# A change to a kernel

A Trainium2 kernel in raw Bass. Each change is traced through the code before it is run; then its result is given, and at the end why.

## The inputs

From the reference program:

~~~python
kernel_name = 'mk_seq_postln_d2_jaxref_r8_b3adc5'
~~~

The reference program's inputs, by name, type and shape:

~~~text
L0_attn_x: float32 [4, 1024, 128]
L0_attn_W_in: float32 [512, 128]
L0_attn_conv_w: float32 [256, 1, 4]
L0_attn_conv_b: float32 [256]
L0_attn_W_x: float32 [33, 256]
L0_attn_W_dt: float32 [256, 1]
L0_attn_b_dt: float32 [256]
L0_attn_A_log: float32 [256, 16]
L0_attn_D_param: float32 [256]
L0_attn_W_out: float32 [128, 256]
L0_ffn_gate_w: float32 [16, 128]
L0_ffn_w_gate_up: float32 [16, 128, 128]
L0_ffn_w_down: float32 [16, 64, 128]
L0_ffn_shared_w_gate: float32 [352, 128]
L0_ffn_shared_w_up: float32 [352, 128]
L0_ffn_shared_w_down: float32 [128, 352]
L0_ffn_shared_gate_w: float32 [1, 128]
L1_attn_W_ih: float32 [80, 128]
L1_attn_W_hh: float32 [80, 20]
L1_attn_b_ih: float32 [80]
L1_attn_b_hh: float32 [80]
L1_attn_W_mu: float32 [3, 20]
L1_attn_b_mu: float32 [3]
L1_attn_W_sig: float32 [1, 20]
L1_attn_b_sig: float32 [1]
L1_ffn_router_w: float32 [4, 128, 4]
L1_ffn_router_b: float32 [4, 4]
L1_ffn_ln_g: float32 [4, 4, 128]
L1_ffn_ln_b: float32 [4, 4, 128]
L1_ffn_w1: float32 [4, 4, 128, 512]
L1_ffn_b1: float32 [4, 4, 512]
L1_ffn_w2: float32 [4, 4, 512, 128]
L1_ffn_b2: float32 [4, 4, 128]
~~~

## The kernel

This version passes the check below. Parts that the changes do not touch are left out, as marked.

~~~python
from contextlib import ExitStack
import concourse.bass as bass
from concourse import mybir
F32 = mybir.dt.float32
BF16 = mybir.dt.bfloat16
ALU = mybir.AluOpType
ACT = mybir.ActivationFunctionType
P = 128
B, T, D = 4, 1024, 128
TAPS = 4
DI, S = 256, 16
NB = DI // P
HALF = 512
NH = T // HALF
CH = 128
NCH = T // CH
CT = B * CH
E0, F0, SH = 16, 64, 352
SB = -(-SH // P)
U0 = E0 * F0 // P + SB
PE_ = 20
L, E1, F1 = 4, 4, 512
FB = F1 // P
EPS = 1e-5
NEVER = -3.0e38
RING = 8
ROWS = 3
def program(nc, A, out):
    with ExitStack() as ctx:
        def sem(name):
            return ctx.enter_context(nc.semaphore(name))
        body(nc, A, ctx, sem, out)
def body(nc, A, ctx, sem, out):
    def sbuf(name, shape, dt=F32):
        return ctx.enter_context(nc.sbuf_tensor(name, shape, dt))
    def psum(name, shape, dt=F32):
        return ctx.enter_context(nc.psum_tensor(name, shape, dt))
    PAD = TAPS - 1
    NS = NB * S
# ... lines 40 to 45 left out
    b_dt = sbuf("b_dt", [P, NB])
    a_neg = sbuf("a_neg", [P, NB, S])
    d_par = sbuf("d_par", [P, NB])
    w_out = sbuf("w_out", [P, NB, P])
# ... lines 50 to 53 left out
    ssm = sbuf("ssm", [2 * S + 1, CT])
    delta = sbuf("delta", [P, NB, B, CH])
    du = sbuf("du", [P, NB, CT])
    y = sbuf("y", [P, NB, CT])
    weighed = sbuf("weighed", [P, 2, CT])
    t_abs, t_inc = y, weighed
    rows = sbuf("rows", [P, ROWS, 2, CT])
    decay = sbuf("decay", [P, RING, B, CH])
    drive = sbuf("drive", [P, 2, B, CH])
    state = sbuf("state", [P, 2, B, CH])
    kc = sbuf("kc", [P, NB, S, B])
    carry = sbuf("carry", [P, NB, S, B])
    rows_dram = nc.dram_tensor("rows_dram", [2, 2, S, CT], F32, kind="Internal").ap()
    comb0_dram = nc.dram_tensor("comb0_dram", [2, E0, CT], F32, kind="Internal").ap()
    comb1_dram = nc.dram_tensor("comb1_dram", [2, E1, CT], F32, kind="Internal").ap()
    w1_dram = nc.dram_tensor("w1_dram", [L * E1, P, F1], F32, kind="Internal").ap()
    ones = sbuf("ones", [P, 1])
    scratch = sbuf("scratch", [P, 1])
    mean_w = sbuf("mean_w", [P, P])
    minus_half = sbuf("minus_half", [P, B])
    w_router0 = sbuf("w_router0", [P, E0])
    w_gate = sbuf("w_gate", [P, U0, P])
# ... lines 76 to 150 left out
    result = sbuf("result", [P, CT])
    p_turn = [psum(f"p_turn{k}", [P, CT]) for k in range(2)]
    p_hid = psum("p_hid", [P, 2, CT])
    p_acc1 = psum("p_acc1", [P, CT])
    p_misc1 = psum("p_misc1", [P, CT])
    p_gate = psum("p_gate", [P, CT])
    p_up = psum("p_up", [P, CT])
    gate_bank = lambda i: p_turn[i % 2].rearrange("p (b t) -> p b t", b=B)
    acc0_bank = lambda q: p_turn[q % 2]
    class Norm:
        def __init__(self, name, misc, small, centred, square):
# ... lines 162 to 173 left out
            self.out_done = sem(name + "_out_done")
    n0 = Norm("n0", p_gate, p_up, hid0, silu)
    n1 = Norm("n1", p_misc1, p_acc1, mdrive, esig)
    m_loaded = sem("m_loaded")
    m_prep = sem("m_prep")
# ... lines 179 to 198 left out
    kc_done = sem("m_kc_done")
    y_begun = sem("m_y_begun")
    rows_loaded = [sem(f"m_rows_loaded{k}") for k in range(ROWS)]
    decay_done = sem("m_decay_done")
    driven = sem("m_driven")
    drive_done = sem("m_drive_done")
    scan_done = sem("m_scan_done")
    carried = sem("m_carried")
    weighed_done = sem("m_weighed_done")
    y_summed = sem("m_y_summed")
    gated = sem("m_gated")
# ... lines 210 to 292 left out
    NL = L + 1
    UN = E1 * FB
    tile = lambda t, j: t[:, j * P:(j + 1) * P]
    flat = lambda t: t.rearrange("p b t -> p (b t)")
    def norm_pe(nm, n, src, ready, extra=None, early=None):
        pe = nc.tensor
# ... lines 299 to 321 left out
    def norm_act(nm, n):
        yield
        nc.scalar.wait_ge(nm.centred_done, n + 1)
        nc.scalar.activation(nm.square[:, :], nm.centred[:, :], ACT.Square).then_inc(nm.square_done, 1)
        yield
        yield
        yield
        yield
# ... lines 330 to 344 left out
    def norm_pool(nm, n):
        yield
        yield
        nc.gpsimd.wait_ge(nm.var_taken, n + 1)
        nc.gpsimd.tensor_tensor(nm.rstd[:, :], nm.var[:, :], minus_half[:, :], ALU.pow).then_inc(nm.rstd_done, 1)
        yield
        yield
        yield
# ... lines 353 to 377 left out
        yield
        yield
        dve.wait_ge(s_tanh, n + 1)
        nc.vector.tensor_scalar(half[:, :, :], tanh_[:, :, :], share_of, share_of, ALU.mult, ALU.add)
        dve.wait_ge(s_step, n * 6 + 5)
        nc.vector.tensor_tensor(mask[:, :, :], left[:, :, 0:E], logit[:, :, 0:E], ALU.not_equal).then_inc(s_step, 1)
        dve.wait_ge(s_step, n * 6 + 6)
        nc.vector.tensor_tensor(comb[:, :, :], mask[:, :, :], half[:, :, :], ALU.mult).then_inc(s_comb, 1)
    def choose_act(n, arg, tanh_, s_arg, s_tanh):
        nc.scalar.wait_ge(s_arg, n + 1)
        nc.scalar.activation(tanh_[:, :, :], arg[:, :, :], ACT.Tanh).then_inc(s_tanh, 1)
    def layer0_pe(q):
        pe = nc.tensor
        if not isinstance(q, int) or q:
            pe.wait_ge(n0.out_done, 2 * q)
            pe.wait_ge(xt_ready, q)
        yield
        yield from norm_pe(n0, 2 * q, xm[:, :], (xm_done, q + 1))
        if isinstance(q, int) and q == 0:
            pe.wait_ge(loaded, 11 * 16)
        pe.wait_ge(n0.out_done, 2 * q + 1)
        for j in range(B):
            mm = nc.tensor.matmul(p_up[:, j * E0:(j + 1) * E0], tile(mid_x, j), w_router0[:, :], start=True, stop=True)
        mm.then_inc(logit_done, 1)
        yield
        nc.tensor.matmul(p_gate[:, :], w_share[:, :].to_broadcast([P, P]), mid_x[:, :], start=True, stop=True)\
            .then_inc(share_done, 1)
        for _ in range(3):
            yield
        pe.wait_ge(comb_done, q + 1)
        for j in range(B):
            mm = nc.tensor.transpose(p_up[0:E0, j * P:(j + 1) * P], comb0[:, j, :], ident[:, :])
        mm.then_inc(combT_done, 1)
        yield
        pe.wait_ge(combT_taken, q + 1)
        pe.wait_ge(share_tanh, q + 1)
        for u in range(U0):
            n = q * U0 + u
            if u:
                pe.wait_ge(act0_done, n)
            nc.tensor.matmul(p_gate[:, :], w_gate[:, u, :], mid_x[:, :], start=True, stop=True).then_inc(gate_done, 1)
            yield
            if u:
                pe.wait_ge(hid_done, n)
            nc.tensor.matmul(p_up[:, :], w_up[:, u, :], mid_x[:, :], start=True, stop=True).then_inc(up_done, 1)
            yield
            if u:
                pe.wait_ge(hidw_done, n)
                if u == 1 and q > 1:
                    pe.wait_ge(h_done, (q - 1) * CH)
                nc.tensor.matmul(acc0_bank(q)[:, :], w_down[:, u - 1, :], hid0w[:, (u - 1) % 2, :],
                                 start=(u == 1), stop=False).then_inc(down_done, 1)
            yield
        pe.wait_ge(hidw_done, (q + 1) * U0)
        nc.tensor.matmul(acc0_bank(q)[:, :], w_down[:, U0 - 1, :], hid0w[:, (U0 - 1) % 2, :],
                         start=False, stop=True).then_inc(down_done, 1)
        yield
        yield from norm_pe(n0, 2 * q + 1, res0[:, :], (n0.src_ready, q + 1))
        pe.wait_ge(n0.out_done, 2 * q + 2)
        for j in range(B):
            mm = nc.tensor.transpose(p_up[:, j * P:(j + 1) * P], tile(x2, j), ident[:, :])
        mm.then_inc(xt_done, 1)
        yield
        if q == 0:
            pe.wait_ge(loaded, 11 * 16)
        pe.wait_ge(n0.src_ready, q + 1)
        nc.tensor.matmul(gate_bank(q), w_ih[:, :], x2[:, :].rearrange("p (b t) -> p b t", b=B),
                         start=True, stop=False, skip_group_check=True).then_inc(in_gates, 1)
    def layer0_act(q):
        act = nc.scalar
        yield
        yield from norm_act(n0, 2 * q)
        yield
        act.wait_ge(share_done, q + 1)
        nc.scalar.activation(share[:, :], p_gate[:, :], ACT.Tanh, scale=0.5).then_inc(share_tanh, 1)
        yield
        choose_act(q, arg0, tanh0, arg_done, tanh_done)
        yield
        yield
        act.wait_ge(combT_done, q + 1)
        if q:
            act.wait_ge(comb_stored, 16 * q)
        nc.scalar.copy(combT0[:, :], p_up[0:E0, :]).then_inc(combT_taken, 1)
        yield
        for u in range(U0):
            n = q * U0 + u
            act.wait_ge(gate_done, n + 1)
            if u:
                act.wait_ge(act0_done, n)
            nc.scalar.activation(silu[:, :], p_gate[:, :], ACT.Tanh, scale=0.5).then_inc(silu_done, 1)
            for _ in range(3):
                yield
        yield
        yield from norm_act(n0, 2 * q + 1)
        act.wait_ge(xt_done, q + 1)
        if not isinstance(q, int) or q > 1:
            act.wait_ge(ss_done, q - 1)
        nc.scalar.copy(xtok[:, bass.ds(q, 1), :, :].rearrange("p o b d -> p (o b d)"), p_up[:, :]).then_inc(xt_ready, 1)
    def layer0_dve(q):
        dve = nc.vector
        yield
        yield from norm_dve(n0, 2 * q, xm[:, :], (xm_done, q + 1), mid_x[:, :])
        yield from choose_dve(q, E0, E0, p_up, None, logit0, left0, top0, mid0, arg0, half0, mask0, comb0, tanh0, 0.25,
                              logit_done, r_step, arg_done, tanh_done, comb_done)
        yield
# ... lines 483 to 485 left out
        def weigh(u):
            n = q * U0 + u
            if u > 1:
                dve.wait_ge(down_done, n - 1)
            dve.wait_ge(hid_done, n + 1)
            if u < E0 // 2:
                dve.wait_ge(rows0_loaded[u % 2], 32 * (q * (E0 // 4) + u // 2 + 1))
                weight = rows0[:, u % 2, :]
            else:
                dve.wait_ge(share_ready, q + 1)
                weight = share[:, :]
            nc.vector.tensor_tensor(hid0w[:, u % 2, :], hid0[:, :], weight, ALU.mult).then_inc(hidw_done, 1)
        for u in range(U0):
# ... lines 499 to 503 left out
            if u:
                dve.wait_ge(hidw_done, n)
            nc.vector.scalar_tensor_tensor(out=hid0[:, :], in0=silu[:, :], scalar=1.0, in1=p_gate[:, :],
                                           op0=ALU.add, op1=ALU.mult).then_inc(act0_done, 1)
            yield
            dve.wait_ge(act0_done, n + 1)
            dve.wait_ge(up_done, n + 1)
            nc.vector.tensor_tensor(hid0[:, :], hid0[:, :], p_up[:, :], ALU.mult).then_inc(hid_done, 1)
            yield
        weigh(U0 - 1)
        dve.wait_ge(down_done, (q + 1) * U0)
        if not isinstance(q, int) or q:
            dve.wait_ge(in_gates, q)
        nc.vector.tensor_tensor(res0[:, :], mid_x[:, :], acc0_bank(q)[:, :], ALU.add).then_inc(n0.src_ready, 1)
        yield
        yield from norm_dve(n0, 2 * q + 1, res0[:, :], (n0.src_ready, q + 1), x2[:, :])
    LAYER = UN + 7
    att_slots = lambda q: 17 + q + 1
    past = lambda q: q * (q + 1) // 2
    FOLD = 19 + 3 * U0
    def layer1_pe(q):
        pe = nc.tensor
        pe.wait_ge(h_done, (q + 1) * CH)
        if not isinstance(q, int) or q:
            pe.wait_ge(n1.out_done, q * NL)
        pe.wait_ge(dt_taken, min(q + 4, NCH) * NB)
# ... lines 530 to 536 left out
        for _ in range(4):
# ... lines 538 to 540 left out
        for i in range(q + 1):
# ... lines 542 to 549 left out
            for j in range(B):
                mm = nc.tensor.matmul(tile(p_acc1, j), tile(weights, j), xtok[:, i, j, :],
                                 start=(i == 0 and j == 0), stop=False, skip_group_check=True)
            mm.then_inc(ctx_part, 1)
            yield
        pe.wait_ge(ws_done, past(q + 1))
        for j in range(B):
            mm = nc.tensor.matmul(p_misc1[:, j:j + 1], tile(at_s[:, 1, :], j), ones[:, :], start=True, stop=True)
        mm.then_inc(ss_summed, 1)
        for _ in range(6):
            yield
        pe.wait_ge(nt_done, q + 1)
        for j in range(B):
            mm = nc.tensor.transpose(tile(p_misc1, j), ntok[:, j, :], ident[:, :])
        mm.then_inc(x3t_done, 1)
        yield
        def mean_of_two(n):
            pe.wait_ge(g_summed, n * E1 - 1)
            nc.tensor.matmul(p_misc1[:, :], mean_w[:, :], part[:, :], start=True, stop=False, skip_group_check=True)
            pe.wait_ge(g_weighted, n * E1)
            nc.tensor.matmul(p_misc1[:, :], mean_w[:, :], terms[:, (E1 - 1) % 2, :], start=False, stop=True,
                             skip_group_check=True).then_inc(n1.mean_done, 1)
        for l in range(L):
            n = q * L + l
            src = x3[:, :] if l == 0 else xl[:, l % 2, :]
            def logits():
                for j in range(B):
                    mm = nc.tensor.matmul(p_hid[:, 0, j * E1:(j + 1) * E1], tile(src, j),
                                          w_router1[:, l * E1:(l + 1) * E1], start=True, stop=True)
                mm.then_inc(g_logit, 1)
            ln = norm_pe(n1, q * NL + l, src, (n1.src_ready, q * NL + l + 1), logits, (lambda: mean_of_two(n)) if l else None)
            for s_ in range(5):
                next(ln)
                if s_ == 4:
                    pe.wait_ge(g_comb, n + 1)
                    for j in range(B):
# ... lines 586 to 589 left out
            for v in range(UN + 2):
# ... lines 591 to 599 left out
                if v >= 2:
# ... lines 601 to 603 left out
                    if f == 0:
                        pe.wait_ge(w2_loaded[e], 16 * (n + 1))
                    if f == 0 and e >= 2:
                        pe.wait_ge(g_weighted, n * E1 + e - 1)
                    nc.tensor.matmul((p_misc1, p_acc1)[e % 2][:, :], w2[:, e, f, :], hid1[:, w % 2, :],
                                     start=(f == 0), stop=(f == FB - 1)).then_inc(g_y, 1)
                yield
        yield from norm_pe(n1, q * NL + L, xl[:, L % 2, :], (n1.src_ready, (q + 1) * NL), None, lambda: mean_of_two((q + 1) * L))
    def layer1_act(q):
        act = nc.scalar
        for _ in range(3):
            yield
        act.wait_ge(mup_done, q * 4 + 4)
        nc.scalar.activation(esig[:, :], p_hid[:, 1, :], ACT.Exp, scale=-1.0).then_inc(esig_done, 1)
        for _ in range(4):
            yield
        for i in range(q + 1):
# ... lines 621 to 627 left out
            act.wait_ge(q_done, past(q) + i + 1)
            nc.scalar.activation(at_w[:, i % 2, :], at_q[:, :], ACT.Exp, scale=-1.0).then_inc(w_done, 1)
            yield
        for _ in range(9):
            yield
        act.wait_ge(x3t_done, q + 1)
        nc.scalar.copy(x3[:, :], p_misc1[:, :]).then_inc(n1.src_ready, 1)
        yield
        for l in range(L):
            n = q * L + l
            ln = norm_act(n1, q * NL + l)
            for s_ in range(5):
                next(ln)
                if s_ == 2:
                    choose_act(n, arg1, tanh1, g_arg, g_tanh)
                if s_ == 4:
                    act.wait_ge(g_combT, n + 1)
                    if n:
                        act.wait_ge(g_comb_stored, 16 * n)
                    nc.scalar.copy(combT1[:, :], p_hid[0:E1, 1, :]).then_inc(g_combT_taken, 1)
                    act.preload_act_table(ACT.Gelu)
                yield
            for v in range(UN + 2):
                if v < UN:
# ... lines 652 to 654 left out
                    nc.scalar.activation(hid1[:, v % 2, :], p_hid[:, v % 2, :], ACT.Gelu,
                                         bias=b1f[:, l * UN + v:l * UN + v + 1]).then_inc(g_gelu, 1)
                    if v == UN - 1 and l < L - 1 and q + 3 < NCH:
                        act.preload_act_table(ACT.Exp)
                yield
        yield from norm_act(n1, q * NL + L)
    def layer1_dve(q):
# ... lines 662 to 711 left out
        dve.wait_ge(ss_summed, q + 1)
        nc.vector.tensor_scalar(ss[:, :], p_misc1[:, 0:B], 1e-24, None, ALU.max).then_inc(ss_done, 1)
        yield
        yield
        dve.wait_ge(rn_done, q + 1)
        dve.wait_ge(xt_ready, q + 1)
        for j in range(B):
            mm = nc.vector.scalar_tensor_tensor(out=rtok[:, j, :], in0=tile(p_acc1, j), scalar=rnorm[:, j:j + 1],
                                                in1=xtok[:, bass.ds(q, 1), j, :].rearrange("p o d -> p (o d)"),
                                                op0=ALU.mult, op1=ALU.add)
# ... lines 722 to 743 left out
        for l in range(L):
# ... lines 745 to 747 left out
            ch = choose_dve(n, E1, 8, p_hid[:, 0, :], b_router1[:, l, :, :], logit1, left1, top1, mid1, arg1, half1, mask1, comb1, tanh1, 0.5,
                            g_logit, g_step, g_arg, g_tanh, g_comb)
            for s_ in range(5):
                next(ln)
                next(ch, None)
                yield
            def weigh(e):
                m = n * E1 + e
                dve.wait_ge(g_y, n * UN + (e + 1) * FB)
                dve.wait_ge(g_rows_loaded[e // 2], 16 * (n + 1))
                nc.vector.scalar_tensor_tensor(out=terms[:, e % 2, :], in0=(p_misc1, p_acc1)[e % 2][:, :],
                                               scalar=b2[:, l * E1 + e:l * E1 + e + 1], in1=comb_b[:, e, :],
                                               op0=ALU.add, op1=ALU.mult).then_inc(g_weighted, 1)
            def add(e):
# ... lines 762 to 766 left out
                first = part[:, :] if l == L - 1 else src
                if e == 0 and l == L - 1:
                    dve.wait_ge(g_x, q + 1)
                nc.vector.tensor_tensor(xl[:, (l + 1) % 2, :] if done else part[:, :], part[:, :] if e else first,
# ... lines 771 to 773 left out
            for v in range(UN + 2):
# ... lines 775 to 778 left out
                if v == UN + 1:
                    weigh(E1 - 1)
                    add(E1 - 1)
                if l == L - 1 and v == 4:
                    nc.vector.tensor_tensor(part[:, :], src, x3[:, :], ALU.add).then_inc(g_x, 1)
                yield
        if not isinstance(q, int) or q:
            dve.wait_ge(stored, q * 16)
        yield from norm_dve(n1, q * NL + L, xl[:, L % 2, :], (n1.src_ready, (q + 1) * NL), result[:, :])
    def layer1_pool(q):
        pool = nc.gpsimd
        for _ in range(8):
# ... lines 791 to 810 left out
        pool.wait_ge(ss_done, q + 1)
        nc.gpsimd.tensor_tensor(rnorm[:, :], ss[:, :], minus_half[:, :], ALU.pow).then_inc(rn_done, 1)
        yield
        yield
        yield
        pool.wait_ge(vt_done, q + 1)
        nc.gpsimd.tensor_tensor(rstd_t[:, :], vtok[:, :], minus_half[:, :], ALU.pow).then_inc(rs_done, 1)
        for _ in range(4):
            yield
# ... lines 820 to 823 left out
    def layer0_pool(q):
        yield
        yield from norm_pool(n0, 2 * q)
        for _ in range(6 + 3 * U0):
            yield
        yield from norm_pool(n0, 2 * q + 1)
    def lstm_pe(i):
        pe = nc.tensor
        pe.wait_ge(h_ready, 2)
        for t in range(CH):
            if i or t:
                pe.wait_ge(h_done, i * CH + t)
            before = hist[:, i % 2, :, t - 1:t] if t else hist[:, 1 - i % 2, :, CH - 1:CH]
            nc.tensor.matmul(gate_bank(i)[:, :, t:t + 1], w_hh[:, :], before,
                             start=False, stop=False, skip_group_check=True).then_inc(gates_done, 1)
            yield
    def lstm_act(i):
        act = nc.scalar
        for t in range(CH):
            n = i * CH + t
            act.wait_ge(gates_done, n + 1)
            gates = gate_bank(i)[0:96, :, t:t + 1].rearrange("p b o -> p (b o)")
            nc.scalar.activation(gates, gates, ACT.Tanh, scale=0.5).then_inc(act_done, 1)
            nc.scalar.activation(cand[:, :], gate_bank(i)[96:128, :, t:t + 1].rearrange("p b o -> p (b o)"), ACT.Tanh)\
                .then_inc(cand_done, 1)
            act.wait_ge(cell_done, n + 1)
            nc.scalar.activation(cell_t[64:64 + PE_, :], cell[32:32 + PE_, :], ACT.Tanh, scale=0.5).then_inc(cell_tanh, 1)
            yield
    def lstm_dve(i):
        dve = nc.vector
        for t in range(CH):
# ... lines 855 to 865 left out
            dve.wait_ge(cell_tanh, n + 1)
            if t == 0 and i > 1:
                dve.wait_ge(mup_done, 4 * (i - 1))
            nc.vector.scalar_tensor_tensor(out=hist[0:PE_, i % 2, :, t:t + 1], in0=gate_bank(i)[64:64 + PE_, :, t:t + 1],
# ... lines 870 to 872 left out
    PRE = 11
    def mamba_pre_pe(u):
        pe = nc.tensor
        x = lambda k: xin[:, u % 2, :, k:k + CH]
        def taps(j, ks):
            for k in ks:
                mm = nc.tensor.matmul(p_hid[:, 1 - j, :].rearrange("p (b t) -> p b t", b=B), w_tap[:, j, k, :], x(k),
                                      start=(k == 0), stop=(k == TAPS - 1))
            if k == TAPS - 1:
                mm.then_inc(conv_done, 1)
# ... lines 883 to 902 left out
        if u > 3:
            pe.wait_ge(n1.out_done, (u - 3) * NL)
        for j, bank in ((0, p_acc1), (1, p_misc1)):
            nc.tensor.matmul(bank[:, :].rearrange("p (b t) -> p b t", b=B), w_in[:, DI + j * P:DI + (j + 1) * P], x(PAD),
                             start=True, stop=True).then_inc(mz_done, 1)
# ... lines 908 to 915 left out
        pe.wait_ge(mz_taken, u * NB + 1)
        for j, bank in ((0, p_hid[:, 0, :]), (1, p_acc1[:, :])):
            nc.tensor.matmul(bank, w_dt[:, j * P:(j + 1) * P], ssm[:, :], start=True, stop=True).then_inc(dt_done, 1)
        yield
        yield
        yield
    def mamba_pre_act(u):
# ... lines 923 to 937 left out
        act.wait_ge(mz_done, u * NB + 1)
        nc.scalar.activation(zs[:, 0, :], p_acc1[:, :], ACT.Silu).then_inc(mz_taken, 1)
        yield
        act.wait_ge(ssm_done, u + 1)
        if u:
            act.wait_ge(ssm_stored, 16 * u)
        nc.scalar.copy(ssm[:, :], p_hid[0:2 * S + 1, 1, :]).then_inc(ssm_taken, 1)
        act.wait_ge(mz_done, u * NB + 2)
        nc.scalar.activation(zs[:, 1, :], p_misc1[:, :], ACT.Silu).then_inc(mz_taken, 1)
        yield
        yield
        for j, bank in ((0, p_hid[:, 0, :]), (1, p_acc1[:, :])):
            act.wait_ge(dt_done, u * NB + j + 1)
            nc.scalar.activation(t_abs[:, j, :], bank, ACT.Abs, bias=b_dt[:, j:j + 1]).then_inc(dt_abs, 1)
            nc.scalar.activation(flat(delta[:, j, :, :]), bank, ACT.Relu, bias=b_dt[:, j:j + 1]).then_inc(dt_taken, 1)
            yield
    def mamba_pre_sp(u):
        for _ in range(8):
            yield
        nc.sync.wait_ge(ssm_taken, u + 1)
        nc.sync.dma_start(rows_dram[u % 2].rearrange("k s t -> (k s) t"), ssm[0:2 * S, :]).then_inc(ssm_stored, 16)
        yield
        yield
        nc.sync.wait_ge(ssm_stored, 16 * (u + 1))
        for s_ in range(ROWS):
            load_rows(u, s_)
        yield
    def load_rows(u, s_):
        n = u * S + s_
        if n >= ROWS:
            nc.sync.wait_ge(weighed_done, (n - ROWS + 1) * NB)
        nc.sync.dma_start(rows[:, n % ROWS, :, :], rows_dram[u % 2, :, s_, :].rearrange("(o k) t -> o k t", o=1).to_broadcast([P, 2, CT]))\
            .then_inc(rows_loaded[n % ROWS], 16)
    def rows_ready(eng, u, s_):
        n = u * S + s_
        eng.wait_ge(rows_loaded[n % ROWS], 16 * (n // ROWS + 1))
    SOFT = 13
    def mamba_soft_act(u):
        act = nc.scalar
        for j in range(NB):
            act.wait_ge(dt_abs, u * NB + j + 1)
            nc.scalar.activation(t_abs[:, j, :], t_abs[:, j, :], ACT.Exp, scale=-1.0).then_inc(soft_exp, 1)
            yield
        yield
        yield
        for j in range(NB):
            act.wait_ge(soft_step, u * NB + j + 1)
            nc.scalar.activation(t_abs[:, j, :], t_abs[:, j, :], ACT.Ln, bias=1.0).then_inc(soft_ln, 1)
        act.preload_act_table(ACT.Exp)
        for _ in range(6):
            yield
        act.wait_ge(kc_arg, (u + 1) * NB)
        nc.scalar.activation(kc[:, :, :, :], kc[:, :, :, :], ACT.Exp).then_inc(kc_exp, 1)
        for _ in range(3):
            yield
    def mamba_soft_dve(u):
# ... lines 994 to 1005 left out
        for j in range(NB):
            dve.wait_ge(soft_fixed, u * NB + j + 1)
            nc.vector.tensor_tensor(flat(delta[:, j, :, :]), flat(delta[:, j, :, :]), t_abs[:, j, :], ALU.add).then_inc(delta_done, 1)
            yield
            dve.wait_ge(delta_done, u * NB + j + 1)
            nc.vector.tensor_tensor(du[:, j, :], flat(delta[:, j, :, :]), xd[:, j, :], ALU.mult).then_inc(du_done, 1)
            yield
        for _ in range(3):
            yield
    def mamba_soft_pool(u):
        pool = nc.gpsimd
        for _ in range(5):
# ... lines 1018 to 1022 left out
        for j in range(NB):
            pool.wait_ge(delta_done, u * NB + j + 1)
            nc.gpsimd.tensor_tensor(kc[:, j, :, :], a_neg[:, j, :].rearrange("p (s o) -> p s o", o=1).to_broadcast([P, S, B]),
                                    delta[:, j, :, 0:1].rearrange("p b o -> p o b").to_broadcast([P, S, B]),
                                    ALU.mult).then_inc(kc_arg, 1)
            nc.gpsimd.tensor_scalar(y[:, j, :], xd[:, j, :], d_par[:, j:j + 1], None, ALU.mult).then_inc(y_begun, 1)
# ... lines 1029 to 1033 left out
        if u:
            pool.wait_ge(carried, u * NS)
        nc.gpsimd.tensor_tensor(kc[:, :, :, :].rearrange("p j s b -> p (j s b)"), kc[:, :, :, :].rearrange("p j s b -> p (j s b)"),
                                carry[:, :, :, :].rearrange("p j s b -> p (j s b)"), ALU.mult).then_inc(kc_done, 1)
        yield
        put_drive(u, 0)
        yield
    def put_drive(u, k):
        pool = nc.gpsimd
        n, s_, j = u * NS + k, k // NB, k % NB
        if k < NB:
            pool.wait_ge(du_done, u * NB + j + 1)
        rows_ready(pool, u, s_)
        if n >= 2:
            pool.wait_ge(scan_done, n - 1)
        nc.gpsimd.tensor_tensor(flat(drive[:, n % 2, :, :]), du[:, j, :], rows[:, (u * S + s_) % ROWS, 0, :], ALU.mult).then_inc(driven, 1)
        pool.wait_ge(driven, n + 1)
        pool.wait_ge(kc_done, u + 1)
        first = drive[:, n % 2, :, 0:1].rearrange("p b o -> p (b o)")
        nc.gpsimd.tensor_tensor(first, first, kc[:, j, s_, :], ALU.add).then_inc(drive_done, 1)
    def mamba_scan_pool(u, early):
        pool = nc.gpsimd
        for k in range(NS):
            n, j = u * NS + k, k % NB
            if k + 1 < NS:
                put_drive(u, k + 1)
            yield
            if not early:
                pool.wait_ge(weighed_done, n + 1)
                if k < NB:
                    pool.wait_ge(y_begun, u * NB + j + 1)
                else:
                    pool.wait_ge(y_summed, n - 1)
                nc.gpsimd.tensor_tensor(y[:, j, :], y[:, j, :], weighed[:, n % 2, :], ALU.add).then_inc(y_summed, 1)
            yield
    def mamba_scan_pe(u, early):
        pe = nc.tensor
        for k in range(NS):
            n, j = u * NS + k, k % NB
            if early and k < NB:
                pe.wait_ge(y_begun, u * NB + j + 1)
                if k == 0:
                    pe.wait_ge(dt_taken, (u + 1) * NB)
                nc.tensor.matmul(p_hid[:, j, :], ident[:, :], y[:, j, :], start=True, stop=False, skip_group_check=True)
            yield
            if early:
                pe.wait_ge(weighed_done, n + 1)
                nc.tensor.matmul(p_hid[:, j, :], ident[:, :], weighed[:, n % 2, :], start=False, stop=(k >= NS - NB),
                                 skip_group_check=True).then_inc(y_summed, 1)
            yield
    def mamba_scan_act(u, early):
        act = nc.scalar
        for k in range(NS):
            n = u * NS + k
            if k:
                save_carry(u, k - 1)
            yield
            yield
    def save_carry(u, k):
        n, s_, j = u * NS + k, k // NB, k % NB
        nc.scalar.wait_ge(scan_done, n + 1)
        nc.scalar.wait_ge(kc_done, u + 1)
        nc.scalar.copy(carry[:, j, s_, :], state[:, n % 2, :, CH - 1:CH].rearrange("p b o -> p (b o)")).then_inc(carried, 1)
    def mamba_scan_dve(u, early):
        dve = nc.vector
        for k in range(NS):
            n, s_ = u * NS + k, k // NB
            dve.wait_ge(decay_done, n + 1)
            dve.wait_ge(drive_done, n + 1)
            if n >= 2:
                dve.wait_ge(carried, n - 1)
                dve.wait_ge(weighed_done, n - 1)
            nc.vector.tensor_tensor_scan(flat(state[:, n % 2, :, :]), flat(decay[:, n % RING, :, :]), flat(drive[:, n % 2, :, :]), 0.0,
                                         ALU.mult, ALU.add).then_inc(scan_done, 1)
            yield
            rows_ready(dve, u, s_)
            if n >= 2:
                dve.wait_ge(y_summed, n - 1)
            if k == 0:
                dve.wait_ge(soft_fixed, (u + 1) * NB)
            dve.wait_ge(scan_done, n + 1)
            nc.vector.tensor_tensor(weighed[:, n % 2, :], flat(state[:, n % 2, :, :]), rows[:, (u * S + s_) % ROWS, 1, :],
                                    ALU.mult).then_inc(weighed_done, 1)
            yield
    def mamba_scan_sp(u, early):
        for k in range(NS):
            s_, j = k // NB, k % NB
            if j == 1 and s_ + ROWS - 1 < S and s_:
                load_rows(u, s_ + ROWS - 1)
            yield
            yield
    def decays(u):
        act = nc.scalar
        for k in range(NS):
            n, s_, j = u * NS + k, k // NB, k % NB
            if k < NB:
                act.wait_ge(delta_done, u * NB + j + 1)
            if n >= RING:
                act.wait_ge(scan_done, n - RING + 1)
            nc.scalar.activation(decay[:, n % RING, :, 1:CH], delta[:, j, :, 1:CH], ACT.Exp, scale=a_neg[:, j, s_:s_ + 1])\
                .then_inc(decay_done, 1)
            yield
    def mamba_leave_act(u, early):
        save_carry(u, NS - 1)
        for _ in range(3):
            yield
    def mamba_leave_dve(u, early):
        dve = nc.vector
        dve.wait_ge(y_summed, (u + 1) * NS)
        for j in range(NB):
            nc.vector.tensor_tensor(du[:, j, :], p_hid[:, j, :] if early else y[:, j, :], zs[:, j, :], ALU.mult).then_inc(gated, 1)
        yield
        yield
        dve.wait_ge(out_done, u + 1)
        if u:
            dve.wait_ge(n0.centred_done, 2 * u - 1)
        nc.vector.tensor_tensor(xm[:, :].rearrange("p (b t) -> p b t", b=B), xin[:, u % 2, :, PAD:],
                                (p_acc1[:, :] if early else p_hid[:, 0, :]).rearrange("p (b t) -> p b t", b=B),
                                ALU.add).then_inc(xm_done, 1)
        yield
    def mamba_leave_pe(u, early):
        pe = nc.tensor
        yield
        pe.wait_ge(gated, (u + 1) * NB)
        if u > 2:
            pe.wait_ge(g_gelu, (u - 2) * L * UN)
        for j in range(NB):
            mm = nc.tensor.matmul(p_acc1[:, :] if early else p_hid[:, 0, :], w_out[:, j, :], du[:, j, :],
                                  start=(j == 0), stop=(j == NB - 1))
        mm.then_inc(out_done, 1)
        yield
        yield
    def mamba_leave_sp(u, early):
        yield
        yield
        if u + 2 < NCH:
            nc.sync.wait_ge(xm_done, u + 1)
            load_x(u + 2)
        yield
    def bulk_sp():
        sp = nc.sync
        for dst, name in ((w_router0[:, :], "w_router0T"), (w_share[:, :], "w_shareT"),
                          (w_gate[:, :, :], "w_gateT"), (w_up[:, :, :], "w_upT"), (w_down[:, :, :], "w_downT"),
                          (w_ih[:, :], "w_ihT"), (w_hh[:, :], "w_hhT"), (hist[PE_:PE_ + 2, :, :, :], "c_ones"),
                          (w_mu[:, :], "w_muT"), (icol[:, :], "c_icol"), (causal[:, :], "c_causal")):
            sp.dma_start(dst, A[name]).then_inc(loaded, 16)
            yield
        for dst, name in ((ln_g[:, :], "ln_gT"), (ln_b[:, :], "ln_bT"), (b1[:, :], "b1T"), (b2[:, :], "b2T")):
            sp.dma_start(dst, A[name]).then_inc(loaded_w, 16)
            yield
# ... lines 1184 to 1195 left out
    def load_x(u):
        nc.sync.dma_start(xin[:, u % 2, :, :], A["xT"][:, :, u * CH - PAD:(u + 1) * CH]).then_inc(xin_loaded[u % 2], 16)
    def fold_pe():
# ... lines 1199 to 1201 left out
        for k in range(L * E1):
            yield
            pe.wait_ge(raw_loaded[k % E1], 16 * (k // E1 + 1))
            for f in range(FB):
                mm = nc.tensor.matmul(p_acc1[:, k * FB + f:k * FB + f + 1], w1[:, k % E1, f * P:(f + 1) * P], ln_b[:, k:k + 1],
                                      start=True, stop=True)
            mm.then_inc(folded, 1)
            for _ in range(2):
                yield
        for _ in range(12):
            yield
    def fold_dve():
        dve = nc.vector
        dve.wait_ge(loaded_w, 4 * 16)
        for k in range(L * E1):
            yield
            yield
            dve.wait_ge(folded, k + 1)
            nc.vector.tensor_scalar(w1[:, k % E1, :], w1[:, k % E1, :], ln_g[:, k:k + 1], None, ALU.mult).then_inc(fold_scaled, 1)
            yield
        nc.vector.tensor_tensor(b1f[:, :], b1[:, :], p_acc1[:, 0:L * UN], ALU.add).then_inc(fold_done, 1)
        for _ in range(12):
            yield
    def load_raw(k):
        nc.sync.dma_start(w1[:, k % E1, :], A["w1T"][k]).then_inc(raw_loaded[k % E1], 16)
    def fold_sp():
        sp = nc.sync
        for k in range(L * E1):
# ... lines 1230 to 1234 left out
            yield
            if k and k + E1 - 1 < L * E1:
                sp.wait_ge(fold_stored, 16 * k)
                load_raw(k + E1 - 1)
# ... lines 1239 to 1244 left out
        for _ in range(12):
            yield
    def load_w1(n, e):
        nc.sync.dma_start(w1[:, e, :], w1_dram[(n % L) * E1 + e]).then_inc(w1_loaded[e], 16)
    def load_w2(n, e):
        nc.sync.dma_start(w2[:, e, :, :], A["w2T"][(n % L) * E1 + e]).then_inc(w2_loaded[e], 16)
    def load_steps(q):
        nc.sync.dma_start(steps[:, q % 2, :, :], A["c_steps"][q].rearrange("(o k) t -> o k t", o=1).to_broadcast([P, 2, CH]))\
            .then_inc(steps_loaded[q % 2], 16)
    def layer0_sp(q):
        sp = nc.sync
        for _ in range(12):
# ... lines 1257 to 1273 left out
        for _ in range(12):
            yield
    def layer1_sp(q):
        sp = nc.sync
        for _ in range(att_slots(q)):
# ... lines 1279 to 1282 left out
        for l in range(L):
            n = q * L + l
            for v in range(LAYER):
# ... lines 1286 to 1296 left out
                e = (w - 6) // FB
                if w >= 6 and (w - 6) % FB == 0 and e < E1 and n + 1 < NCH * L:
                    sp.wait_ge(g_h, n * UN + (e + 1) * FB)
                    load_w1(n + 1, e)
# ... lines 1301 to 1307 left out
        for _ in range(5):
# ... lines 1309 to 1311 left out
    def nothing(n):
        for _ in range(n):
            yield
    SCAN, LEAVE = 2 * NS, 3
    EARLY = 2
    PREP = NB * TAPS + 2
    L0_AT = 4
    def period(i, of, soft):
        lstm = of.get("lstm")
        lstm = lstm(i) if lstm and 0 <= i < NCH else nothing(CH if 0 <= i < NCH else 0)
        layer1 = of["layer1"](i - 1) if i >= 1 else None
        layer0 = of["layer0"](i + 1) if i + 1 < NCH and "layer0" in of else None
        fold = of["fold"]() if i == 0 and "fold" in of else None
        u = i + 2
        early = False
# ... lines 1327 to 1330 left out
        if u + 1 < NCH:
            pre, soft_next = get("pre", PRE, u + 1), get("soft", SOFT, u + 1)
        burst = of["decays"](u) if u < NCH and "decays" in of else nothing(NS)
        att = att_slots(i - 1) if layer1 else 0
        ends = att + L * LAYER + 5 if layer1 else 0
# ... lines 1336 to 1338 left out
        def advance(g, what, n):
            if done[what] <= n:
                next(g, None)
                done[what] += 1
        total = max(CH if i < NCH else 0, ends)
        tail = ends - 5
        while slot < total or (u < NCH and done["leave"] <= LEAVE) or (u + 1 < NCH and done["pre"] <= PRE) \
                or (i == 0 and done["fold"] <= fold_slots):
            next(lstm, None)
            if layer1:
                next(layer1, None)
            o = (slot - att) % LAYER
            heavy = layer1 is not None and slot >= att and 6 <= o < LAYER - 1 and slot < tail
            if layer0 and not (heavy and slot < CH) and slot >= (L0_AT if layer1 else 0):
                next(layer0, None)
            if i == 0:
                advance(fold, "fold", fold_slots) if fold else done.__setitem__("fold", done["fold"] + 1)
            if u + 1 < NCH and done["pre"] > PRE:
                advance(soft_next, "soft", SOFT)
            if u < NCH:
                if soft[1] <= SOFT:
                    next(soft[0], None)
                    soft[1] += 1
                elif layer1 is None:
                    if done["scan"] == 0:
                        for _ in range(6):
                            next(burst, None)
                    elif done["scan"] % 2 == 0:
                        next(burst, None)
                    if done["scan"] <= SCAN:
                        advance(scan, "scan", SCAN)
                elif heavy:
                    advance(scan, "scan", SCAN)
                if layer1 and att - 1 <= slot < tail - 2:
                    for _ in range({22: 1, 0: 2, 1: 2, 2: 2, 3: 1}.get(o, 0)):
                        next(burst, None)
                if slot >= tail and (done["scan"] > SCAN or (layer1 and done["scan"] >= SCAN)) and done["leave"] <= LEAVE:
                    if done["scan"] == SCAN:
                        next(scan, None)
                        done["scan"] += 1
                    advance(leave, "leave", LEAVE)
            if u + 1 < NCH and (slot >= tail if i else done["leave"] > LEAVE - 1 and done["fold"] > fold_slots):
                advance(pre, "pre", PRE)
            slot += 1
        for g in (layer1, layer0):
            for _ in g or ():
                pass
        return [soft_next, done["soft"]]
    def opening(of):
        get = lambda what, u, n, *a: of[what](u, *a) if what in of else nothing(n)
        def unit(u):
            burst = of["decays"](u) if "decays" in of else nothing(NS)
            yield from get("soft", u, SOFT)
            scan = get("scan", u, SCAN, True)
            bulk = of["bulk"]() if u == 0 and "bulk" in of else nothing(0)
            for k in range(SCAN):
                if k == 0:
                    for _ in range(6):
                        next(burst, None)
                elif k % 2 == 0:
                    next(burst, None)
                next(scan)
                if k >= 4 and k % 2 == 0:
                    next(bulk, None)
                yield
            next(scan, None)
            for _ in bulk:
                pass
            yield from get("leave", u, LEAVE, True)
            yield from get("pre", u + 1, PRE)
        for _ in get("pre", 0, PRE):
            pass
        for _ in unit(0):
            pass
        second = unit(1)
        layer0 = of["layer0"](0) if "layer0" in of else nothing(0)
        live = [second, layer0]
        while live:
            live = [g for g in live if next(g, live) is not live]
    def whole(of):
        opening(of)
        if "start" in of:
            of["start"]()
        soft = [of["soft"](2) if "soft" in of else nothing(SOFT), 0]
        for i in range(NCH + 1):
            soft = period(i, of, soft)
    with nc.Block() as block:
        @block.sync
        def _(sp):
            for dst, name in ((w_in[:, :], "w_inT"), (conv_b[:, :], "conv_bT"), (w_x[:, :, :], "w_xT"), (w_dt[2 * S:2 * S + 1, :], "w_dtT"),
                              (b_dt[:, :], "b_dtT"), (a_neg[:, :, :], "a_logT"), (d_par[:, :], "d_parT"), (ident[:, :], "c_ident"),
                              (w_out[:, :, :], "w_outT")):
                sp.dma_start(dst, A[name]).then_inc(m_loaded, 16)
            sp.dma_start(y[:, :, :].rearrange("p j t -> p (j t)"),
                         A["conv_wT"].rearrange("(o j) k c -> o (j k c)", o=1).to_broadcast([P, NB * TAPS * P])).then_inc(m_loaded, 16)
            sp.dma_start(xin[:, 0, :, PAD:], A["xT"][:, :, 0:CH]).then_inc(xin_loaded[0], 16)
            load_x(1)
            whole(dict(pre=mamba_pre_sp, bulk=bulk_sp, scan=mamba_scan_sp, leave=mamba_leave_sp, fold=fold_sp, layer0=layer0_sp, layer1=layer1_sp))
            sp.wait_ge(stored, NCH * 16)
        @block.gpsimd
        def _(pool):
            nc.gpsimd.memset(mean_w[:, :], 1.0 / D).then_inc(prep_p, 1)
            nc.gpsimd.memset(ones[:, :], 1.0).then_inc(prep_p, 1)
            nc.gpsimd.memset(minus_half[:, :], -0.5).then_inc(prep_p, 1)
            nc.gpsimd.memset(logit0[:, :, E0:], -NEVER).then_inc(prep_p, 1)
            nc.gpsimd.memset(logit1[:, :, 4:8], NEVER).then_inc(prep_p, 1)
            nc.gpsimd.memset(logit1[:, :, 8:16], -NEVER).then_inc(prep_p, 1)
            nc.gpsimd.memset(cell[:, :], 0.0).then_inc(prep_p, 1)
# ... lines 1447 to 1449 left out
            nc.gpsimd.memset(w_dt[0:2 * S, :], 0.0).then_inc(prep_p, 1)
            nc.gpsimd.memset(decay[:, :, :, 0:1], 0.0).then_inc(prep_p, 1)
            nc.gpsimd.memset(carry[:, :, :, :], 0.0).then_inc(prep_p, 1)
            pool.wait_ge(prep_p, 12)
            pool.wait_ge(m_prep, PREP)
            whole(dict(soft=mamba_soft_pool, scan=mamba_scan_pool, layer0=layer0_pool, layer1=layer1_pool))
        @block.tensor
        def _(pe):
            pe.wait_ge(prep_p, 12)
            def start():
                pe.wait_ge(loaded, 11 * 16)
                pe.wait_ge(loaded_w, 9 * 16)
                pe.wait_ge(prep_v, 3)
            of = dict(pre=mamba_pre_pe, scan=mamba_scan_pe, leave=mamba_leave_pe, fold=fold_pe, layer0=layer0_pe, layer1=layer1_pe, lstm=lstm_pe)
            whole(dict(of, start=start))
        @block.scalar
        def _(act):
            act.wait_ge(prep_p, 12)
            act.wait_ge(m_loaded, 10 * 16)
            nc.scalar.activation(a_neg[:, :, :], a_neg[:, :, :], ACT.Exp).then_inc(m_prep, 1)
            whole(dict(pre=mamba_pre_act, soft=mamba_soft_act, scan=mamba_scan_act, leave=mamba_leave_act, decays=decays,
                       layer0=layer0_act, layer1=layer1_act, lstm=lstm_act))
        @block.vector
        def _(dve):
# ... lines 1474 to 1480 left out
            dve.wait_ge(m_prep, 1 + NB * TAPS)
            nc.vector.tensor_scalar(a_neg[:, :, :], a_neg[:, :, :], -1.0, None, ALU.mult).then_inc(m_prep, 1)
            def start():
                dve.wait_ge(loaded, 11 * 16)
                dve.wait_ge(loaded_w, 9 * 16)
                nc.vector.tensor_scalar(w_hh[0:PE_, :], w_hh[0:PE_, :], 0.5, None, ALU.mult).then_inc(prep_v, 1)
                nc.vector.tensor_scalar(w_mu[0:PE_, :], w_mu[0:PE_, :], 0.5, None, ALU.mult).then_inc(prep_v, 1)
                dve.wait_ge(prep_v, 2)
                nc.vector.tensor_copy(w_mub[:, :, :], w_mu[:, :].rearrange("p (n o) -> p n o", o=1).to_broadcast([PE_ + 2, 4, P]))\
                    .then_inc(prep_v, 1)
                dve.sem_inc(h_ready, 1)
# ... lines 1492 to 1494 left out
def kernel(**a):
# ... lines 1496 to 1556 left out
    for name, v in arrays.items():
        v = np.ascontiguousarray(v)
        ins["in_" + name] = v
        A[name] = nc.dram_tensor("in_" + name, v.shape, _mybir.dt.from_np(v.dtype), kind="ExternalInput").ap()
    out = nc.dram_tensor("out_xT", (P, B, T), F32, kind="ExternalOutput").ap()
    program(nc, A, out)
    r = _run(nc, [ins], core_ids=[0])
    return r.results[0]["out_xT"].transpose(1, 2, 0)
~~~

## The check

Each version is built for the chip and then run in the instruction-level simulator with its race detector on. The run must end, and the outputs must be finite and agree with the reference within bounds. A version can fail by a data race, a semaphore race, a deadlock, NaN or inf, wrong values, a read of memory that it has not written, or a refusal by the build. The simulator fills memory that was never written with NaN and refuses most reads of bytes that still belong to an earlier tile.

## Change 1, to the kernel above

~~~diff
--- before.py
+++ after.py
@@ -425,6 +425,8 @@
                 pe.wait_ge(hidw_done, n)
                 if u == 1 and q > 1:
                     pe.wait_ge(h_done, (q - 1) * CH)
+                if u == 1 and q < 2:
+                    pe.wait_ge(carried, (q + 1) * NS)
                 nc.tensor.matmul(acc0_bank(q)[:, :], w_down[:, u - 1, :], hid0w[:, (u - 1) % 2, :],
                                  start=(u == 1), stop=False).then_inc(down_done, 1)
             yield
@@ -1089,11 +1091,20 @@
                 save_carry(u, k - 1)
             yield
             yield
+    def state_tile(u, k):
+        if u == 0 or u == 1 and k % 2 == 0:
+            return p_turn[k % 2 if u == 0 else 1][:, :]
+        return flat(state[:, k % 2, :, :])
+    def decay_tile(u, k):
+        if u < 2:
+            return ((p_gate, p_up), (p_misc1, p_acc1))[u][k % 2].rearrange("p (b t) -> p b t", b=B)
+        return decay[:, (u * NS + k) % RING, :, :]
     def save_carry(u, k):
         n, s_, j = u * NS + k, k // NB, k % NB
         nc.scalar.wait_ge(scan_done, n + 1)
         nc.scalar.wait_ge(kc_done, u + 1)
-        nc.scalar.copy(carry[:, j, s_, :], state[:, n % 2, :, CH - 1:CH].rearrange("p b o -> p (b o)")).then_inc(carried, 1)
+        nc.scalar.copy(carry[:, j, s_, :], state_tile(u, k).rearrange("p (b t) -> p b t", b=B)[:, :, CH - 1:CH].rearrange("p b o -> p (b o)"))\
+            .then_inc(carried, 1)
     def mamba_scan_dve(u, early):
         dve = nc.vector
         for k in range(NS):
@@ -1103,7 +1114,7 @@
             if n >= 2:
                 dve.wait_ge(carried, n - 1)
                 dve.wait_ge(weighed_done, n - 1)
-            nc.vector.tensor_tensor_scan(flat(state[:, n % 2, :, :]), flat(decay[:, n % RING, :, :]), flat(drive[:, n % 2, :, :]), 0.0,
+            nc.vector.tensor_tensor_scan(state_tile(u, k), flat(decay_tile(u, k)), flat(drive[:, n % 2, :, :]), 0.0,
                                          ALU.mult, ALU.add).then_inc(scan_done, 1)
             yield
             rows_ready(dve, u, s_)
@@ -1112,7 +1123,7 @@
             if k == 0:
                 dve.wait_ge(soft_fixed, (u + 1) * NB)
             dve.wait_ge(scan_done, n + 1)
-            nc.vector.tensor_tensor(weighed[:, n % 2, :], flat(state[:, n % 2, :, :]), rows[:, (u * S + s_) % ROWS, 1, :],
+            nc.vector.tensor_tensor(weighed[:, n % 2, :], state_tile(u, k), rows[:, (u * S + s_) % ROWS, 1, :],
                                     ALU.mult).then_inc(weighed_done, 1)
             yield
     def mamba_scan_sp(u, early):
@@ -1128,9 +1139,12 @@
             n, s_, j = u * NS + k, k // NB, k % NB
             if k < NB:
                 act.wait_ge(delta_done, u * NB + j + 1)
-            if n >= RING:
-                act.wait_ge(scan_done, n - RING + 1)
-            nc.scalar.activation(decay[:, n % RING, :, 1:CH], delta[:, j, :, 1:CH], ACT.Exp, scale=a_neg[:, j, s_:s_ + 1])\
+            ring = 2 if u < 2 else RING
+            if n >= ring:
+                act.wait_ge(scan_done, n - ring + 1)
+            if u < 2 and k < 2:
+                nc.scalar.activation(decay_tile(u, k)[:, :, 0:1], minus_half[:, :].rearrange("p (b o) -> p b o", o=1), ACT.Copy, scale=0.0)
+            nc.scalar.activation(decay_tile(u, k)[:, :, 1:CH], delta[:, j, :, 1:CH], ACT.Exp, scale=a_neg[:, j, s_:s_ + 1])\
                 .then_inc(decay_done, 1)
             yield
     def mamba_leave_act(u, early):
@@ -1393,7 +1407,7 @@
             bulk = of["bulk"]() if u == 0 and "bulk" in of else nothing(0)
             for k in range(SCAN):
                 if k == 0:
-                    for _ in range(6):
+                    for _ in range(2):
                         next(burst, None)
                 elif k % 2 == 0:
                     next(burst, None)
~~~

### Trace

1. The diff, hunk by hunk.
 - `layer0_pe`: for q of 0 or 1, at u == 1, PE adds `pe.wait_ge(carried, (q + 1) * NS)` before the first write of `acc0_bank(q)`.
 - `state_tile`: u = 0 uses `p_turn[k % 2]`. u = 1 uses `p_turn[1]` for even k and SBUF `state[:, 1]` for odd k. Later u use `state[:, k % 2]`.
 - `decay_tile`: u = 0 uses `p_gate`/`p_up`, u = 1 uses `p_misc1`/`p_acc1`, and later u use the SBUF ring.
 - `save_carry`, the scan and the `weighed` multiply read or write through these names.
 - `decays`: the ring is 2 for u < 2, and an added ACT Copy fills column 0 for k < 2.
 - `opening`: the first burst takes 2 decays instead of 6.

2. Shapes and operand legality. CT = 512 fp32 is 2 KiB, one bank. The eight banks are `p_turn` (2), `p_hid` (2), `p_acc1`, `p_misc1`, `p_gate` and `p_up`; no memory is added. The scan at u = 0 has `decay` in PSUM, `drive` in SBUF and its output in PSUM. The Trainium skill (PSUM) allows VectorE at most one PSUM tensor input, and there is one. `weighed` reads one PSUM tile and SBUF `rows`. All writes into PSUM are fp32 from ACT or DVE, so they are legal. The ACT Copy reads `minus_half` [P, B] as [P, 4, 1] and writes [P, 4, 1].

3. Is column 0 of each decay tile written before the scan reads it? At u = 0, k = 0 the Copy writes columns 0 of `p_gate`; k = 1 writes those of `p_up`. The Exp writes columns 1 to 127 and increments `decay_done`. The Copy has no increment but precedes the Exp on ACT, a strict FIFO queue. Both are datapath instructions, and the increment belongs to the later one. Source `minus_half` is -0.5 and is memset before ACT's `act.wait_ge(prep_p, 12)`. The zero result multiplies a finite state and gives zero, as the old memset did. Result -0.0 multiplies a finite state and gives zero, as the old memset did. For k = 2..31 the Exp leaves column 0 alone. At u = 1 the Copy runs again for `p_misc1` and `p_acc1`. The value persists if nothing else writes those banks meanwhile; the next steps test that.

4. Who else touches `p_gate` and `p_up` in u = 0? In `opening`, `unit(0)` is exhausted before layer0(0) begins. The printed parts of `mamba_pre_pe` use `p_hid`, `p_acc1` and `p_misc1`. Then norm n0 uses `p_gate`/`p_up`, with `(xm_done, 1)` passed as its ready condition; the body of `norm_pe` is partly left out. `xm_done` 1 follows `gated`, which follows `dve.wait_ge(y_summed, 32)`, which follows PE's `weighed_done` 32. Every scan read of those banks is finished by then.

5. Who else touches `p_misc1` and `p_acc1` in u = 1? pre(1) writes z into both, then dt into `p_acc1`. ACT reads z and dt itself. `decays(1)` k = 0 waits `delta_done` 3 and k = 1 waits 4, both downstream of those ACT reads. Layer0(0), which interleaves, prints only `p_gate`, `p_up` and `p_turn[0]`. Leave(1) writes `p_acc1` after `gated` 4, hence after `y_summed` 64 and all scans. pre(2) and `fold_pe` come behind that wait in PE program order. Some lines of `mamba_pre_pe` and `layer0_dve` are left out; the printed ones show no intruder.

6. Decay reuse with ring 2. n = 2 waits `scan_done` 1, so scan 0 has finished reading `p_gate`. n = 16 waits 15, freeing tile 14. n = 31 waits 30. u = 1: n = 32 waits 31 and n = 33 waits 32, then n = 34 waits 33, which frees `p_misc1`. While ACT writes n + 2 in one bank, DVE reads n + 1 in the other, so write and read banks differ. u = 2, n = 64, waits 57 and enters the SBUF ring, whose column 0 comes from the initial memset.

7. Can the shorter lookahead lock up? ACT slot 0 issues decays 0 and 1. Slot 2m issues decay m + 1, waiting for scan m - 1, which DVE issues at slot 2m - 2. The same ACT slot already holds `save_carry(m - 1)`, which waits for that scan. Scan m needs decay m from ACT slot 2m - 2 and `carried` m - 1. Example m = 1: decay 2 waits scan 0, which has decay 0. m = 16: decay 17 waits scan 15, whose decay was issued at slot 28. m = 31 makes the generator finish, and 2 + 31 calls cover 32 decays. The same index difference holds while layer0(0) interleaves.

8. State reuse. In u = 0, n = 2 overwrites `p_turn[0]` after `carried` 1 and `weighed_done` 1. In u = 1, n = 34 overwrites `p_turn[1]` after 33 of each, so n = 32 was read by both. The border is different: n = 31 and n = 32 both use `p_turn[1]`, but scan 32 waits only `carried` 31. Is carry 31 read before the overwrite? Pool's kc multiply waits `pool.wait_ge(carried, u * NS)` = 32, then increments `kc_done` to 2. `put_drive(1, 0)` waits `kc_done` 2 before incrementing `drive_done`, and scan 32 waits `drive_done` 33. That chain closes the border for ACT. Weighed 31 is finished by `y_summed` 32 in leave(0). Entering u = 2, n = 65 takes `state[:, 1]` after `carried` 64 and `weighed_done` 64.

9. PE against `p_turn`. q = 0 writes `p_turn[0]` after `carried` 32, and `xm_done` 1 earlier covers DVE reads. During u = 1 only `p_turn[1]` is used, so acc0(0) is in another bank. q = 1 writes `p_turn[1]` after `carried` 64, while `xm_done` 2 covers weighed 62. Carry 63 is issued by `mamba_leave_act(1)` in the opening, so the wait is met. Only ACT increments `carried`, always upward. LSTM(0) uses `p_turn[0]` after layer0(0), and its matmul starts with `start=True`, so stale written-bits do not enter a sum.

10. Do two engines meet in one bank? `save_carry` n (ACT read) and weighed n (DVE read) are both released by `scan_done` n + 1, and at u = 0 both read `p_turn[k % 2]` on all partitions. Nothing printed orders them. The Trainium skill (PSUM) says colliding reads also raise `PSUM_COLLISION` on hardware. Neither access writes the bank, so there is no data hazard in memory contents, and the check is the simulator with its race detector. The printed text defines a race as accesses that nothing orders, with bank conflicts included. Whether a read pair counts there is not shown; at n = 0, 16 and 31 the pair has the same form. This stays an open risk.

11. Weighing. Legality, column 0, ring reuse, the n = 31/32 border, PE handover and progress all close on printed lines. The riskiest new accesses are the overwrite of `p_turn[1]` by scan 32, closed by `pool.wait_ge(carried, u * NS)` with `kc_done` and `drive_done`, and the unordered read pair of step 10, which stays a risk for a race verdict. The forecast is that the version passes, with a bank conflict as the main alternative.

Verdict before the run: it passes the check (chance of passing: 71 in 100).

### Result

The version failed with a data race.

~~~text
PsumBankConflict: PSUM bank conflict (core 0): Activation READ(p_turn0) and the earlier DVE READ(p_turn0) both use PSUM bank 0, partitions 0-31, and nothing orders them: the earlier instruction is DVE instruction #19 and engine Activation is only synchronized with DVE instructions through #18.
Prior Instruction I-19947 : DVE TensorTensor wait:S[m_scan_done]>=1 out=[dt.float32@weighed_set:[[1024, 128], [1, 512]]] in=[dt.float32@p_turn0_set:[[512, 128], [1, 512]], dt.float32@rows_set+512:[[3072, 128], [1, 512]]] op=AluOpType.mult  update:S[m_weighed_done]++1
Current Instruction I-10924 : ACT TensorCopy wait:S[m_kc_done]>=1 out=[dt.float32@carry_set:[[128, 128], [1, 4]]] in=[dt.float32@p_turn0_set+127:[[512, 128], [128, 4]]]  update:S[m_carried]++1
~~~

## Trying a fix

Step 10 found this fault. The message is its n = 0 pair: DVE instruction #19, the `weighed` multiply, and Activation's `carry` copy share `p_turn0`, while Activation is synchronized only through DVE #18. `save_carry` needs a wait for `weighed_done` n + 1 wherever u < 2.

~~~diff
--- before.py
+++ after.py
@@ -1104,4 +1104,6 @@
         nc.scalar.wait_ge(scan_done, n + 1)
         nc.scalar.wait_ge(kc_done, u + 1)
+        if u < 2:
+            nc.scalar.wait_ge(weighed_done, n + 1)
         nc.scalar.copy(carry[:, j, s_, :], state_tile(u, k).rearrange("p (b t) -> p b t", b=B)[:, :, CH - 1:CH].rearrange("p b o -> p (b o)"))\
             .then_inc(carried, 1)
~~~

The added wait puts every ACT read of `p_turn` after the DVE multiply on the same tile, including n = 31 in `mamba_leave_act`. DVE issues that multiply at slot 2k + 1 and ACT saves that carry at slot 2k + 2; the multiply needs only earlier carries, so no cycle appears. `weighed_done` rises only on DVE. The remaining risk is a hidden conflict in a left-out line that uses `p_misc1`, `p_acc1`, `p_gate` or `p_up`. A pass is likely. Chance of passing: 80 in 100.

The patched version passed the check.

The pass confirms the cause and shows that the check finds no second fault; the patched version was not run on a chip. The wait cures the fault and gives up the overlap of the two reads. "wherever u < 2" is too wide: at u = 1, odd k reads SBUF `state[:, 1]`, so the wait is not needed there. "every ACT read of `p_turn`" takes in `lstm_act` too: it also reads those banks, later in ACT's program order and so behind this wait. No other printed place needs mending.

## Why change 1 failed

The rule that decides comes from the Trainium skill (PSUM): two engines on one bank and quadrant conflict, reads against reads included. Before the change both reads were of SBUF `state`, where the bank rule does not apply.

A chip could be harmed: the skill gives an error status and wrong data for ScalarE and VectorE reads that collide. Whether these two overlap in time there was not tested.

The trace in hindsight. Step 10 found the exact pair, then excused it: "Neither access writes the bank, so there is no data hazard in memory contents", and "Whether a read pair counts there is not shown". The skill's PSUM page, which the step had cited, counts reads against reads as a collision with wrong data. Step 10 also says that the printed text defines a race with bank conflicts included; the check as printed names a data race and gives no such definition. Nothing printed orders the pair, so a failure should have been the forecast rather than step 10's "open risk", which step 11 weighed as only the main alternative.

Step 10 also says that the pair has the same form at n = 0, 16 and 31. That holds, and even k at u = 1 has it too; odd k there reads SBUF `state[:, 1]` and is free of it.

Step 6 compares a DVE read and an ACT write in different decay banks, which stands. Step 8 orders accesses two tiles apart and at the 31/32 border, which also stands, but it does not order the two readers of one tile. Step 9 is wrong if it means that the LSTM matmul has `start=True`: the matmul in `lstm_pe` has `start=False`, and the `start=True` is on the `in_gates` matmul at the end of `layer0_pe`, which comes before it. This had no part in the failure.

To carry over. When a buffer moves from SBUF to PSUM, list every pair of engines that touch one tile, two readers released by the same semaphore value included, and require an order for each pair in one bank and quadrant.
